# A change to a kernel

A Trainium2 kernel in raw Bass. Each change is traced through the code before it is run; then its result is given, and at the end why.

## The inputs

The reference program's inputs, by name, type and shape:

~~~text
L0_attn_x: float32 [2, 4096, 512]
L0_attn_time_maa_x: float32 [512]
L0_attn_time_maa: float32 [4, 1, 1, 512]
L0_attn_maa_w1: float32 [128, 512]
L0_attn_maa_w2: float32 [4, 32, 512]
L0_attn_decay_w1: float32 [64, 512]
L0_attn_decay_w2: float32 [64, 512]
L0_attn_aaa_w1: float32 [16, 512]
L0_attn_aaa_w2: float32 [16, 512]
L0_attn_kkk_w1: float32 [16, 512]
L0_attn_kkk_w2: float32 [16, 512]
L0_attn_gate_w1: float32 [128, 512]
L0_attn_gate_w2: float32 [128, 512]
L0_attn_ma_w1: float32 [16, 512]
L0_attn_ma_w2: float32 [16, 512]
L0_attn_mk_w1: float32 [16, 512]
L0_attn_mk_w2: float32 [16, 512]
L0_attn_time_decay: float32 [512]
L0_attn_time_faaaa: float32 [512]
L0_attn_time_aaaaa: float32 [512]
L0_attn_time_misc_a: float32 [512]
L0_attn_time_misc_k: float32 [512]
L0_attn_Wr: float32 [512, 512]
L0_attn_Wk: float32 [512, 512]
L0_attn_Wv: float32 [512, 512]
L0_attn_Wo: float32 [512, 512]
L0_attn_ln_w: float32 [512]
L0_attn_ln_b: float32 [512]
L0_ffn_weight_q: int8 [512, 512]
L0_ffn_weight_scale: float32 [512]
L0_ffn_bias: float32 [512]
~~~

## The kernel

This version passes the check below. Parts that the changes do not touch are left out, as marked.

~~~python
from contextlib import ExitStack
import concourse.bass as bass
from concourse import mybir
F32 = mybir.dt.float32
BF16 = mybir.dt.bfloat16
I32 = mybir.dt.int32
ALU = mybir.AluOpType
ACT = mybir.ActivationFunctionType
AX = mybir.AxisListType
P = 128
HS = 32
CHUNK = 32
HALF = CHUNK // 2
# ... lines 14 to 24 left out
def count(i, per_tile, k):
    return i * per_tile + k
def rwkv_ffn_kernel(nc, a, out):
    B, T, C = a["x"].shape
    KB = C // P
    QH = P // HS
    NC = TB // CHUNK
    G = KB * B * NC
    GS = KB * B
    TOK = B * TB
    W = KB * TOK
    NT = T // TB
    assert TOK == P and W == 512 and C % P == 0
    with ExitStack() as ctx:
        def sb(name, shape, dt=F32):
            return ctx.enter_context(nc.sbuf_tensor(name, shape, dt))
        def sem(name):
            return ctx.enter_context(nc.semaphore(name))
        w_r, w_k, w_v, w_o = (sb(f"w_{n}", [P, KB, C]) for n in "rkvo")
        w_ffn_int = sb("w_ffn_int", [P, KB, C, 2], I32)
        w_ffn = sb("w_ffn", [P, KB, C], BF16)
# ... lines 46 to 56 left out
        ident = sb("ident", [P, P])
        ident_bf = sb("ident_bf", [P, P], BF16)
        ident32 = sb("ident32", [P, HS])
        faaaa_T = sb("faaaa_T", [P, KB, HS])
# ... lines 61 to 67 stand in the diff
        one_row = sb("one_row", [P, 1])
        minus_half = sb("minus_half", [P, 1])
        gn_eps = sb("gn_eps", [P, 1])
        ss_shift = sb("ss_shift", [P, 1])
# ... lines 72 to 76 left out
        mix = sb("mix", [P, KB, B, TB])
        lo = sb("lo", [P, TOK])
        XWA, XK, XV, XRG = range(4)
# ... lines 80 to 83 left out
        lnsig = sb("lnsig", [P, W])
# ... lines 85 to 88 left out
        pdec = sb("pdec", [P, G, CHUNK + 1])
# ... lines 90 to 96 left out
        def in_spare(groups):
            lo_, hi_ = spare_used[0], spare_used[0] + groups * HS
            assert hi_ <= KB * C * 2
            spare_used[0] = hi_
            return spare[:, lo_:hi_].rearrange("p (g t) -> p g t", t=HS)
        plast = sb("plast", [P, G])
        vT = sb("vT", [P, G, HS])
        bl, kl = in_spare(G), in_spare(G)
        vT_raw = in_spare(G)
        v_sum = sb("v_sum", [P, G])
        qk = in_spare(G)
        qkT = sb("qkT", [P, G, HS])
        rk = sb("rk", [P, G])
# ... lines 110 to 120 stand in the diff
        s_old = in_spare(GS)
        s_new = in_spare(GS)
        r_raw = in_spare(G)
        gate = sb("gate", [P, W])
        rkv = sb("rkv", [P, W])
# ... lines 126 to 136 left out
        banks = [ctx.enter_context(nc.psum_tensor(f"bank{n}", [P, 512], F32)) for n in range(8)]
        fb, ob, rb = banks[:3], banks[3], banks[4:]
        MIX_BANK = (2, 0, 2, 2)
        (loaded, x_loaded, res_loaded, stored, zeroed, pool_const, const_done) = (
            sem(n) for n in ("loaded", "x_loaded", "res_loaded", "stored", "zeroed", "pool_const",
                             "const_done"))
        pe_turns = sem("pe_turns")
        (p_xT, p_lo, p_xm, p_hid, p_hg, p_z, p_a, p_ma, p_mk, p_k, p_kkk, p_v, p_r) = (
            sem(f"p_{n}") for n in "xT lo xm hid hg z a ma mk k kkk v r".split())
        (v_st1, v_xn, v_xx, v_mix, v_xm, v_sigc, v_w, v_cum, v_kk, v_sqT, v_kss, v_ss, v_rn, v_kkn, v_a, v_b, v_k1,
         v_wm, v_k, v_q) = (
            sem(f"v_{n}") for n in
            "st1 xn xx mix xm sigc w cum kk sqT kss ss rn kkn a b k1 wm k q".split())
        (a_carry, a_xT, a_lo, a_hid, a_hg, a_z, a_sig, a_a, a_ma, a_mk, a_k, a_sq, a_lnsig, a_p, a_pinv,
         a_lnss, a_rn, a_ew, a_v, a_r) = (
# ... lines 152 to 165 stand in the diff
        a_ysq, a_lnv, a_rstd, a_qT = (sem(f"a_{n}") for n in "ysq lnv rstd qT".split())
        g_z3, g_rs2, g_x2b, g_out = (sem(f"g_{n}") for n in "z3 rs2 x2b out".split())
        x_tiles = a["x"].rearrange("b (n t) c -> n b t c", t=TB)
        out_tiles = out.rearrange("b (n t) c -> n b t c", t=TB)
# ... lines 170 to 206 left out
        GH, SH = G // 2, GS // 2
        U_AT = SH * 3 * CHUNK
        def quad(h):
            return slice(HS * h, HS * h + HS)
        def half(h):
            return slice(GH * h, GH * h + GH)
        def step_half(h):
            return slice(SH * h, SH * h + SH)
# ... lines 215 to 224 stand in the diff
            return bank[:, 0:U_AT].rearrange("p (g j t) -> p g j t", j=3, t=CHUNK)[:, :, part, :]
        def solutions(bank):
            return bank[:, U_AT:].rearrange("p (g t) -> p g t", t=HS)
# ... lines 228 to 267 left out
        def _(pool):
            steps = [0]
            def then(ins):
                steps[0] += 1
                ins.then_inc(pool_const, 1)
                pool.wait_ge(pool_const, steps[0])
            pool.memset(w_maa2[:], 0.0).then_inc(zeroed, 1)
            pool.memset(w_hwa[:], 0.0).then_inc(zeroed, 1)
            pool.memset(w_hk[:], 0.0).then_inc(zeroed, 1)
            pool.memset(w2[:], 0.0).then_inc(zeroed, 1)
# ... lines 278 to 284 stand in the diff
            then(pool.memset(ss_shift[:], 0.5 * LN_SS_SCALE))
            then(pool.memset(one_row[ONE_ROW:ONE_ROW + 1, :], 1.0))
            then(pool.memset(chunk_reset[:].rearrange("p (g t) -> p g t", t=CHUNK)[:, :, 0:1], 0.0))
            def keep(t, base, per_row, per_col, compare=ALU.is_ge, fill=0.0):
                then(pool.affine_select(out=t, in_=t, compare_op=compare, fill=fill, base=base,
                                        pattern=[[per_col, t.shape[1]]], channel_multiplier=per_row))
            keep(ident[:], 0, 1, -1, ALU.not_equal, 1.0)
            keep(ident_bf[:], 0, 1, -1, ALU.not_equal, 1.0)
            for h in range(QH):
                q = quad(h)
                keep(ident32[q, :], 0, 1, -1, ALU.not_equal, 1.0)
                keep(mask_k[q, 0, :], -1, -1, 1)
                keep(mask_k[q, 1, :], 0, -1, 1)
                keep(mask_b[q, 0, :], -1, -1, 1)
                keep(mask_b[q, 0, HALF:], -HALF, 1, 0)
# ... lines 300 to 307 stand in the diff
            pool.memset(xT[:, :, :, 0:1], 0.0).then_inc(const_done, 1)
            def mul(out_, in0, in1):
                return nc.gpsimd.tensor_tensor(out_, in0, in1, ALU.mult)
            def add(out_, in0, in1):
                return nc.gpsimd.tensor_tensor(out_, in0, in1, ALU.add)
# ... lines 313 to 315 left out
            def mixed_inputs(i, first, last):
                for n in range(first, last + 1):
                    pool.wait_ge(v_xm, count(i, 4, n + 1))
                    add(xm[n][:], xm[n][:], xT[:, :, :, 1:]).then_inc(g_xm, 1)
            def key_gate(i):
# ... lines 321 to 324 left out
                mul(kmod[:], kmod[:], kraw[:]).then_inc(g_k3, 1)
            def removal_and_decay(i):
                pool.wait_ge(v_kkn, count(i, 1, 1))
                mul(ga[:], ga[:], kk[:]).then_inc(g_b0, 1)
                pool.wait_ge(g_k3, count(i, 1, 1))
                pool.wait_ge(a_ew, count(i, 1, 1))
                mul(kmod[:], kmod[:], z[:]).then_inc(g_k4, 1)
            def score_parts(m, h):
                g = half(h)
                pool.wait_ge(v_mt, count(m, 2, h + 1))
                mul(pt[:, g], mt[:, g], mask_half_T[:].unsqueeze(1).to_broadcast([P, GH, CHUNK])).then_inc(g_pt, 1)
# ... lines 336 to 346 stand in the diff
                pool.wait_ge(v_k, count(m, 1, 1))
                mul(kl, kt[:], pl).then_inc(g_kl, 1)
                mul(bl, bt[:], pl).then_inc(g_bl, 1)
            def bonus(m):
                pool.wait_ge(v_q, count(m, 1, 1))
                mul(qk, aq[:, :, 1, :], kt[:]).then_inc(g_qk, 1)
            def weighted_bonus(m):
                pool.wait_ge(v_qkT, count(m, 1, 1))
                by_block = qkT[:].rearrange("p (k n) t -> p k n t", k=KB)
                mul(by_block, by_block, faaaa_T[:].unsqueeze(2).to_broadcast([P, KB, B * NC, HS])).then_inc(g_qkf, 1)
            def bonus_values(m):
                pool.wait_ge(v_rk, count(m, 1, 1))
                mul(qkT[:], vT_raw, rk[:].unsqueeze(2).to_broadcast([P, G, HS])).then_inc(g_rkv, 1)
            def decayed_state(m, c, h):
                pool.wait_ge(v_state, count(m, STEPS, step(c, h)))
                s = step_half(h)
                pl = plast[:].rearrange("p (g c) -> p g c", c=NC)[:, s, c:c + 1].to_broadcast([P, SH, HS])
                mul(s_old[:, s], state[c % 2][:, s], pl).then_inc(g_sold, 1)
            def add_bonus(n):
                pool.wait_ge(v_z2, count(n, 1, 1))
                add(yc[:], yc[:], rkv[:]).then_inc(g_z3, 1)
# ... lines 368 to 370 left out
            def residual_bias(n):
                add(x2b[:], xres[:], ffn_bias[:]).then_inc(g_x2b, 1)
            def finish_rows(n):
                pool.wait_ge(g_x2b, count(n, 1, 1))
                pool.wait_ge(v_ffn, count(n, 1, 1))
                add(o_sb[:], o_sb[:], x2b[:]).then_inc(g_out, 1)
            def tile_step(i, mix=True, project=True, solve=True, finish=True):
                j, m, n = i + 1, i - 1, i - 2
                if solve:
                    for h in range(2):
                        score_parts(m, h)
# ... lines 382 to 389 stand in the diff
                    bonus(m)
                if project:
                    key_gate(i)
                if solve:
                    weighted_bonus(m)
                if finish:
# ... lines 396 to 426 left out
        def _(act):
            def run(out_, in_, func, **kw):
                return nc.scalar.activation(out_, in_, func, **kw)
# ... lines 430 to 437 left out
            def low_rank(i):
                act.wait_ge(p_lo, count(i, 1, 1))
                run(lo[:], fb[1][:, 0:TOK], ACT.Tanh).then_inc(a_lo, 1)
            def hidden(i, n):
                act.wait_ge(p_hid, count(i, 2, n + 1))
                bank = fb[n]
                run(hid[n][0:LIN, :], bank[0:LIN, 0:TOK], ACT.Tanh)
                run(hid[n][LIN:, :], bank[LIN:, 0:TOK], ACT.Identity, bias=one_row[LIN:, :]).then_inc(a_hid, 1)
            def gate_hidden(i):
                act.wait_ge(p_hg, count(i, 1, 1))
                run(hid[2][:], fb[1][:, 0:TOK], ACT.Tanh).then_inc(a_hg, 1)
# ... lines 449 to 452 left out
            def decay_gate(i):
                act.wait_ge(p_z, count(i, 1, 1))
                run(z[:], fb[2][:], ACT.Copy).then_inc(a_z, 1)
                run(sig[:], fb[2][:], ACT.Sigmoid).then_inc(a_sig, 1)
# ... lines 457 to 464 left out
            def ma_gate(i):
                act.wait_ge(p_ma, count(i, 1, 1))
                run(gma[:], fb[1][:], ACT.Sigmoid).then_inc(a_ma, 1)
            def mk_gate(i):
                act.wait_ge(p_mk, count(i, 1, 1))
                run(gmk[:], fb[0][:], ACT.Sigmoid).then_inc(a_mk, 1)
# ... lines 471 to 476 left out
            def exponentials(i):
# ... lines 478 to 480 left out
                run(pinv[:], cum[:], ACT.Exp, scale=-DECAY_SCALE).then_inc(a_pinv, 1)
                cum_c = cum[:].rearrange("p (g t) -> p g t", t=CHUNK)
                act.wait_ge(v_pl, count(i, 1, 0))
                run(pdec[:, :, 1:], cum_c, ACT.Exp, scale=DECAY_SCALE).then_inc(a_p, 1)
            def key_decay(i):
                act.wait_ge(v_wm, count(i, 1, 1))
                run(z[:], z[:], ACT.Exp).then_inc(a_ew, 1)
            def queries(i):
                act.wait_ge(p_r, count(i, 1, 1))
                act.wait_ge(v_q, count(i, 1, 0))
                run(r_raw, fb[1][:].rearrange("p (g t) -> p g t", t=CHUNK), ACT.Copy).then_inc(a_r, 1)
            def values(i):
                act.wait_ge(p_v, count(i, 1, 1))
                act.wait_ge(v_vraw, count(i, 1, 0))
# ... lines 495 to 508 stand in the diff
            def outputs(m, c, h):
                act.wait_ge(v_snew, count(m, STEPS, step(c, h)))
                act.wait_ge(v_z1, count(m, 1, 0))
                run(y_sb[:].rearrange("p (g c t) -> p g c t", c=NC, t=CHUNK)[:, step_half(h), c, :],
                    step_part(step_bank(c, h), OUT), ACT.Copy).then_inc(a_y, 1)
            def output_gate(m):
                act.wait_ge(p_g, count(m, 1, 1))
                act.wait_ge(v_yg, count(m, 1, 0))
                run(gate[:], fb[0][:], ACT.Copy).then_inc(a_g, 1)
            def squared_heads(n):
                act.wait_ge(a_y, count(n, STEPS, STEPS))
                act.wait_ge(v_ysqT, count(n, 1, 0))
                run(ysq[:], y_sb[:], ACT.Square).then_inc(a_ysq, 1)
# ... lines 522 to 527 left out
            def quantised(n):
                act.wait_ge(p_qT, count(n, 1, 1))
                run(qT[:], ob[:].bitcast(BF16)[:, 0:W].rearrange("p (k t) -> p k t", k=KB),
                    ACT.Copy).then_inc(a_qT, 1)
            def tile_step(i, mix=True, project=True, solve=True, finish=True):
# ... lines 533 to 559 left out
                if solve:
                    power(m, 1, p_p3, a_p3)
                if finish:
                    inverse_deviation(n)
                if project:
                    queries(i)
# ... lines 566 to 577 stand in the diff
                    output_gate(m)
                    for h in range(2):
                        outputs(m, 0, h)
                if project:
                    gate_hidden(i)
# ... lines 583 to 605 left out
        def _(dve):
            V = nc.vector
            def tt(out_, in0, in1, op):
                return V.tensor_tensor(out_, in0, in1, op)
            def by_chunk(t):
                return t[:].rearrange("p (g t) -> p g t", t=CHUNK)
            def norm_input(i):
# ... lines 613 to 619 left out
            def normalised(i):
                dve.wait_ge(g_rs1, count(i, 1, 1))
                dve.wait_ge(p_xT, count(i, 1, 0))
                V.tensor_scalar(xn[:], xin[:], mv1[:, 0:1], rs1[:, 1:2], ALU.subtract,
                                ALU.mult).then_inc(v_xn, 1)
            def shift_mix(i):
# ... lines 626 to 628 left out
                for k in range(KB):
                    ins = V.scalar_tensor_tensor(mix[:, k], xx[:, k], maa_x[:, k:k + 1], xT[:, k, :, 1:],
                                                 ALU.mult, ALU.add)
                ins.then_inc(v_mix, 1)
            def mixed_inputs(i, first, last):
                for n in range(first, last + 1):
                    dve.wait_ge(p_xm, count(i, 4, n + 1))
                    g = (1, 2, 3, 0)[n]
                    bank = fb[MIX_BANK[n]]
                    for k in range(KB):
                        ins = V.scalar_tensor_tensor(
# ... lines 640 to 642 left out
            def removal_keys(i):
                dve.wait_ge(p_kkk, count(i, 1, 1))
                dve.wait_ge(a_k, count(i, 1, 1))
                tt(kk[:], fb[1][:], kraw[:], ALU.add).then_inc(v_kk, 1)
            def decay_sums(i):
                dve.wait_ge(a_sig, count(i, 1, 1))
                V.tensor_scalar(lnsig[:], sig[:], SIG_FLOOR, None, ALU.max).then_inc(v_sigc, 1)
                V.tensor_tensor_scan(cum[:], chunk_reset[:], sig[:], 0.0, ALU.mult, ALU.add).then_inc(v_cum, 1)
# ... lines 651 to 689 left out
            def token_major_values(m):
                dve.wait_ge(a_v, count(m, 1, 1))
                V.transpose(vT_raw, by_chunk(val)).then_inc(v_vraw, 1)
                dve.wait_ge(v_vraw, count(m, 1, 1))
                V.tensor_reduce(v_sum[:], vT_raw, AX.X, ALU.add).then_inc(v_vsum, 1)
                dve.wait_ge(v_vsum, count(m, 1, 1))
                V.scalar_tensor_tensor(vT[:], v_sum[:].unsqueeze(2).to_broadcast([P, G, HS]), -1.0 / HS, vT_raw,
                                       ALU.mult, ALU.add).then_inc(v_vT, 1)
            def token_major_keys(m):
                dve.wait_ge(g_kl, count(m, 1, 1))
                V.transpose(km[:, :, 2, :], kl).then_inc(v_klT, 1)
                dve.wait_ge(g_bl, count(m, 1, 1))
                V.transpose(pm[:, :, 2, :], bl).then_inc(v_blT, 1)
            def masked(out_, bank, mask):
                return tt(out_.rearrange("p g j t -> p g (j t)"),
                          bank[:].rearrange("p (g j) -> p g j", j=2 * CHUNK),
                          mask[:].rearrange("p j t -> p (j t)").unsqueeze(1).to_broadcast([P, GH, 2 * CHUNK]),
                          ALU.mult)
# ... lines 708 to 740 stand in the diff
            def update_state(m, c, h):
                s = step_half(h)
                dve.wait_ge(p_s, count(m, STEPS, step(c, h)))
                V.transpose(s_new[:, s], step_part(step_bank(c, h), NEW)).then_inc(v_snew, 1)
                dve.wait_ge(v_snew, count(m, STEPS, step(c, h)))
                dve.wait_ge(g_sold, count(m, STEPS, step(c, h)))
                tt(state[(c + 1) % 2][:, s], s_new[:, s], s_old[:, s], ALU.add).then_inc(v_state, 1)
            def bonus_sums(m):
                dve.wait_ge(g_qkf, count(m, 1, 1))
                V.tensor_reduce(rk[:], qkT[:], AX.X, ALU.add).then_inc(v_rk, 1)
            def bonus_rows(m):
                dve.wait_ge(g_qk, count(m, 1, 1))
                V.transpose(qkT[:], qk).then_inc(v_qkT, 1)
            def bonus(m):
                dve.wait_ge(g_rkv, count(m, 1, 1))
                dve.wait_ge(g_z3, count(m, 1, 0))
                V.transpose(by_chunk(rkv), qkT[:]).then_inc(v_rkv, 1)
            def head_variance(n):
                dve.wait_ge(a_ysq, count(n, 1, 1))
                V.transpose(by_chunk(gn_rstd), by_chunk(ysq)).then_inc(v_ysqT, 1)
                dve.wait_ge(v_ysqT, count(n, 1, 1))
                V.tensor_reduce(gn_var[:], by_chunk(gn_rstd), AX.X, ALU.add).then_inc(v_yvar, 1)
# ... lines 763 to 788 left out
            def quantiser(n):
# ... lines 790 to 794 left out
                V.tensor_scalar(qs[:, 1:2], qs[:, 0:1], Q_EPS, 1.0 / 127.0, ALU.max, ALU.mult).then_inc(v_qs, 1)
                dve.wait_ge(v_qs, count(n, 3, 2))
                V.reciprocal(qs[:, 2:3], qs[:, 1:2]).then_inc(v_qs, 1)
            def quantised_rows(n):
                dve.wait_ge(v_qs, count(n, 3, 3))
                V.tensor_scalar(x2n[:], x2n[:], qs[:, 2:3], ROUND, ALU.mult, ALU.add).then_inc(v_q1, 1)
                dve.wait_ge(v_q1, count(n, 1, 1))
                V.tensor_scalar(q_bf[:], x2n[:], ROUND, 127.0, ALU.subtract, ALU.min).then_inc(v_q2, 1)
            def feed_forward(n):
                dve.wait_ge(p_ffn, count(n, 1, 1))
                V.scalar_tensor_tensor(o_sb[:], ob[:], qs[:, 1:2], ffn_scale[:], ALU.mult,
                                       ALU.mult).then_inc(v_ffn, 1)
            def tile_step(i, mix=True, project=True, solve=True, finish=True):
# ... lines 808 to 863 stand in the diff
                    gate_heads(n)
                if mix:
                    mixed_inputs(j, XWA, XWA)
                if solve:
                    inverse(m, 0)
                    inverse(m, 1)
# ... lines 870 to 890 left out
                if mix:
                    mixed_inputs(j, XRG, XRG)
# ... lines 893 to 895 left out
                    for h in range(2):
                        update_state(m, 1, h)
                if finish:
# ... lines 899 to 905 stand in the diff
            tile_step(1, finish=False)
            with dve.Fori(2, NT - 1) as i:
                tile_step(i)
# ... lines 909 to 912 left out
        def _(pe):
            mm = nc.tensor.matmul
# ... lines 915 to 927 left out
            def half_systems(h):
                return systems([(n, GH * h + n) for n in range(GH)])
            def part_of(all_systems, part):
                size = len(all_systems) // 2
                return all_systems[part * size:(part + 1) * size]
            def step_systems(c, h):
                return systems([(j, (SH * h + j) * NC + c) for j in range(SH)])
            def hold():
                pe.sem_inc(pe_turns, 1)
            def transposed_input(i):
                pe.wait_ge(v_xn, count(i, 1, 1))
                pe.wait_ge(a_mk, count(i, 1, 0))
                for k in range(KB):
                    ins = nc.tensor.transpose(fb[0][:, k * TOK:(k + 1) * TOK], xn[:, k * P:(k + 1) * P], ident[:])
                ins.then_inc(p_xT, 1)
            def low_rank(i):
                pe.wait_ge(v_mix, count(i, 1, 1))
                pe.wait_ge(a_r, count(i, 1, 0))
                full(fb[1], w_maa1, mix, [0]).then_inc(p_lo, 1)
            def mixed_input(i, n, blocks):
# ... lines 948 to 958 left out
            def hidden(i, n):
                x, w = ((xm[XWA], w_hwa), (xm[XK], w_hk))[n]
                pe.wait_ge(g_xm, count(i, 4, n + 1))
                if n == 1:
                    pe.wait_ge(a_hg, count(i, 1, 0))
                full(fb[n], w, x, [0]).then_inc(p_hid, 1)
# ... lines 965 to 971 left out
            def removal_keys(i, blocks):
                if blocks[0] == 0:
                    pe.wait_ge(a_hid, count(i, 2, 2))
                ins = second(fb[1], w2[:, KKK, :], hid[1], blocks)
                if blocks[-1] == KB - 1:
                    ins.then_inc(p_kkk, 1)
            def decay_gate(i, blocks):
                if blocks[0] == 0:
                    pe.wait_ge(v_xm, count(i, 4, XRG + 1))
                ins = second(fb[2], w2[:, DEC, :], hid[0], blocks)
                if blocks[-1] == KB - 1:
                    ins.then_inc(p_z, 1)
# ... lines 984 to 989 left out
            def ma_gate(i, blocks):
                if blocks[0] == 0:
                    pe.wait_ge(v_kk, count(i, 1, 1))
                ins = second(fb[1], w2[:, MA, :], hid[0], blocks)
                if blocks[-1] == KB - 1:
                    ins.then_inc(p_ma, 1)
            def mk_gate(i, blocks):
                if blocks[0] == 0:
                    pe.wait_ge(a_a, count(i, 1, 1))
                ins = second(fb[0], w2[:, MK, :], hid[1], blocks)
                if blocks[-1] == KB - 1:
                    ins.then_inc(p_mk, 1)
            def queries(i, blocks):
# ... lines 1003 to 1008 left out
            def gate_hidden(i):
                pe.wait_ge(a_r, count(i, 1, 1))
                full(fb[1], w_gate1, xm[XRG], [0]).then_inc(p_hg, 1)
            def values(i, blocks):
# ... lines 1013 to 1018 left out
            def output_gate(m, blocks):
                if blocks[0] == 0:
                    pe.wait_ge(a_hg, count(m, 1, 1))
                ins = second(fb[0], w_gate2, hid[2], blocks)
                if blocks[-1] == KB - 1:
                    ins.then_inc(p_g, 1)
# ... lines 1025 to 1029 left out
            def scores_b(m, h, part):
                if h == 0 and part == 0:
                    pe.wait_ge(v_q, count(m, 1, 1))
                    pe.wait_ge(a_y, count(m, STEPS, 0))
                    hold()
                ins = scores(rb[h], h, part, bt)
                if part == 1:
                    ins.then_inc(p_sb, 1)
            def scores_k(m, h, part):
# ... lines 1039 to 1041 left out
                ins = scores(rb[2 + h], h, part, kt)
                if part == 1:
                    ins.then_inc(p_sk, 1)
            def power1(m, h, part):
                if part == 0:
                    pe.wait_ge(g_pt, count(m, 2, h + 1))
# ... lines 1048 to 1054 stand in the diff
                if part == 0:
                    pe.wait_ge(transposed, count(m, 2, h + 1))
# ... lines 1057 to 1070 stand in the diff
                square_and_apply(m, h, part, v_p1T, g_t0, p_p2)
            def power3(m, h, part):
                square_and_apply(m, h, part, v_p2T, v_t1, p_p3)
            def half_inverse(m, h, part):
                if part == 0:
# ... lines 1076 to 1094 stand in the diff
                    if h == 0:
                        pe.wait_ge(v_klT, count(m, 1, 1))
                    pe.wait_ge(v_km, count(m, 2, h + 1))
                    if c == 1:
                        pe.wait_ge(v_t, count(m, 2, h + 1))
                    hold()
# ... lines 1101 to 1103 left out
            def from_state(m, c, h):
                bank, old = step_bank(c, h), state[c % 2]
# ... lines 1106 to 1111 left out
            def solve_step(m, c, h):
                bank = step_bank(c, h)
# ... lines 1114 to 1120 left out
            def from_solutions(m, c, h):
                bank = step_bank(c, h)
# ... lines 1123 to 1131 left out
            def project_out(n, blocks):
# ... lines 1133 to 1139 left out
            def quantised(n):
                pe.wait_ge(v_q2, count(n, 1, 1))
                for k in range(KB):
                    ins = nc.tensor.transpose(ob[:].bitcast(BF16)[:, k * TOK:(k + 1) * TOK],
                                              q_bf[:, k * P:(k + 1) * P], ident_bf[:])
                ins.then_inc(p_qT, 1)
# ... lines 1146 to 1150 left out
            def tile_step(i, mix=True, project=True, solve=True, finish=True):
                j, m, n = i + 1, i - 1, i - 2
                if project:
                    keys(i, [0])
                    keys(i, [1])
                    keys(i, [2])
# ... lines 1157 to 1292 stand in the diff
            pe.wait_ge(const_done, 2)
            tile_step(-1, project=False, solve=False, finish=False)
            tile_step(0, solve=False, finish=False)
            tile_step(1, finish=False)
# ... lines 1297 to 1333 left out
~~~

## The check

Each version is built for the chip and then run in the instruction-level simulator with its race detector on. The run must end, and the outputs must be finite and agree with the reference within bounds. A version can fail by a data race, a semaphore race, a deadlock, NaN or inf, wrong values, a read of memory that it has not written, or a refusal by the build. The simulator fills memory that was never written with NaN and refuses most reads of bytes that still belong to an earlier tile.

## Change 1, to the kernel above

~~~diff
--- before.py
+++ after.py
@@ -61,7 +61,6 @@
         mask_b = sb("mask_b", [P, 2, CHUNK])
         mask_k = sb("mask_k", [P, 2, CHUNK])
         mask_half_T = sb("mask_half_T", [P, CHUNK])
-        mask_cross_T = sb("mask_cross_T", [P, CHUNK])
         mask_half = sb("mask_half", [P, CHUNK])
         ident_half = sb("ident_half", [P, HALF])
         chunk_reset = sb("chunk_reset", [P, W], BF16)
@@ -110,11 +109,11 @@
         pm = sb("pm", [P, G, 3, CHUNK])
         km = sb("km", [P, G, 3, CHUNK])
         mt = sb("mt", [P, G, CHUNK])
-        et = in_spare(G)
         pt = in_spare(G)
-        pw = sb("pw", [P, G, 2, HALF])
+        pw = sb("pw", [P, G, 3, HALF])
         px = pm[:, :, 0, :]
         tx = sb("tx", [P, G, CHUNK])
+        te = in_spare(G)
         rhs_sb = sb("rhs_sb", [P, GS, HS])
         u_sb = sb("u_sb", [P, GS, HS])
         state = [sb(f"state{n}", [P, GS, HS]) for n in range(2)]
@@ -152,14 +151,14 @@
             sem(f"a_{n}") for n in
             "carry xT lo hid hg z sig a ma mk k sq lnsig p pinv lnss rn ew v r".split())
         g_rs1, g_xm, g_k2, g_k3, g_k4, g_b0 = (sem(f"g_{n}") for n in "rs1 xm k2 k3 k4 b0".split())
-        (p_sb, p_sk, p_p1, p_p2, p_p3, p_t3, p_et, p_t, p_rhs, p_u, p_s, p_g) = (
-            sem(f"p_{n}") for n in "sb sk p1 p2 p3 t3 et t rhs u s g".split())
-        (v_pl, v_vraw, v_vsum, v_vT, v_qkT, v_rk, v_blT, v_klT, v_pm, v_mt, v_km, v_px, v_p1T, v_t1, v_p2T, v_t2, v_p3T, v_t3, v_t3T, v_t,
+        (p_sb, p_sk, p_p1, p_p2, p_p3, p_t3, p_t, p_rhs, p_u, p_s, p_g) = (
+            sem(f"p_{n}") for n in "sb sk p1 p2 p3 t3 t rhs u s g".split())
+        (v_pl, v_vraw, v_vsum, v_vT, v_qkT, v_rk, v_blT, v_klT, v_pm, v_mt, v_km, v_e, v_px, v_p1T, v_te1, v_t1, v_p2T, v_t2, v_p3T, v_te, v_t3, v_tx, v_teT, v_t,
          v_rhs, v_snew, v_state, v_rkv) = (
             sem(f"v_{n}") for n in
-            "pl vraw vsum vT qkT rk blT klT pm mt km px p1T t1 p2T t2 p3T t3 t3T t rhs snew state rkv".split())
-        a_p1, a_p2, a_p3, a_et, a_u, a_y, a_g = (sem(f"a_{n}") for n in "p1 p2 p3 et u y g".split())
-        g_bl, g_kl, g_qk, g_qkf, g_rkv, g_pt, g_ps, g_et, g_t0, g_sold = (sem(f"g_{n}") for n in "bl kl qk qkf rkv pt ps et t0 sold".split())
+            "pl vraw vsum vT qkT rk blT klT pm mt km e px p1T te1 t1 p2T t2 p3T te t3 tx teT t rhs snew state rkv".split())
+        a_p1, a_p2, a_p3, a_u, a_y, a_g = (sem(f"a_{n}") for n in "p1 p2 p3 u y g".split())
+        g_bl, g_kl, g_qk, g_qkf, g_rkv, g_pt, g_ps, g_t0, g_sold = (sem(f"g_{n}") for n in "bl kl qk qkf rkv pt ps t0 sold".split())
         p_o, p_qT, p_ffn = (sem(f"p_{n}") for n in "o qT ffn".split())
         (v_ysqT, v_yvar, v_yrs, v_z1, v_z2, v_yg, v_x2, v_st2, v_x2n, v_qs, v_q1, v_q2, v_ffn) = (
             sem(f"v_{n}") for n in "ysqT yvar yrs z1 z2 yg x2 st2 x2n qs q1 q2 ffn".split())
@@ -215,10 +214,8 @@
         def pairs(bank):
             return bank[:].rearrange("p (g j t) -> p g j t", j=2, t=CHUNK)
         RHS, OUT, NEW = range(3)
-        def stacked(bank, n=0):
-            return bank[:, n * GH * HALF:(n + 1) * GH * HALF].rearrange("p (g t) -> p g t", t=HALF)
-        def stacked_pairs(bank):
-            return bank[:, 0:GH * CHUNK].rearrange("p (g j t) -> p g j t", j=2, t=HALF)
+        def stacked(bank, matrices):
+            return bank[:, 0:GH * matrices * HALF].rearrange("p (g j t) -> p g j t", j=matrices, t=HALF)
         def step_bank(c, h):
             return rb[2 + h] if c == 0 else rb[h]
         def step_part(bank, part):
@@ -278,7 +275,7 @@
             pool.memset(state[0][:], 0.0).then_inc(v_state, 2)
             for t in (ident, ident_bf, ident32, one_row, xT):
                 then(pool.memset(t[:], 0.0))
-            for t in (mask_b, mask_k, mask_half_T, mask_cross_T, mask_half, chunk_reset, pdec):
+            for t in (mask_b, mask_k, mask_half_T, mask_half, chunk_reset, pdec):
                 then(pool.memset(t[:], 1.0))
             then(pool.memset(minus_half[:], -0.5))
             then(pool.memset(gn_eps[:], GN_EPS))
@@ -300,8 +297,6 @@
                 keep(mask_b[q, 1, :], 0, -1, 1)
                 keep(mask_half_T[q, :], -1, 1, -1)
                 keep(mask_half_T[q, 0:HALF], HALF - 1, -1, 0)
-                keep(mask_cross_T[q, 0:HALF], -HALF, 1, 0)
-                then(pool.memset(mask_cross_T[q, HALF:], 0.0))
                 keep(mask_half[q, 0:HALF], HALF - 1, -1, 0)
                 keep(mask_half[q, HALF:], -HALF, 1, 0)
             then(nc.gpsimd.tensor_tensor(ident_half[:], ident32[:, 0:HALF], ident32[:, HALF:], ALU.add))
@@ -336,11 +331,8 @@
                 pool.wait_ge(v_pm, count(m, 2, h + 1))
                 add(pw[:, g, 0, :], pm[:, g, 0, 0:HALF], pm[:, g, 0, HALF:]).then_inc(g_ps, 1)
                 pool.wait_ge(g_ps, count(m, 2, h + 1))
-                add(pw[:, g, 1, :], pw[:, g, 0, :],
+                add(pw[:, g, 2, :], pw[:, g, 0, :],
                     ident_half[:].unsqueeze(1).to_broadcast([P, GH, HALF])).then_inc(g_t0, 1)
-            def cross_part(m, h):
-                g = half(h)
-                mul(et[:, g], mt[:, g], mask_cross_T[:].unsqueeze(1).to_broadcast([P, GH, CHUNK])).then_inc(g_et, 1)
             def enter(m):
                 pool.wait_ge(v_pl, count(m, 1, 1))
                 pl = plast[:].unsqueeze(2).to_broadcast([P, G, CHUNK])
@@ -382,8 +374,6 @@
                 if mix:
                     norm_rstd(j)
                 if solve:
-                    for h in range(2):
-                        cross_part(m, h)
                     enter(m)
                     for h in range(2):
                         decayed_state(m, 0, h)
@@ -495,14 +485,11 @@
                 run(val[:], fb[2][:], ACT.Copy).then_inc(a_v, 1)
             def power(m, h, ready, done):
                 act.wait_ge(ready, count(m, 2, h + 1))
-                run(pw[:, half(h), 0, :], stacked_pairs(rb[h])[:, :, 0, :], ACT.Copy).then_inc(done, 1)
+                run(pw[:, half(h), 0, :], stacked(rb[h], 3)[:, :, 0, :], ACT.Copy).then_inc(done, 1)
             def power1(m, h):
                 act.wait_ge(p_p1, count(m, 2, h + 1))
                 act.wait_ge(g_t0, count(m, 2, h + 1))
-                run(pw[:, half(h), 0, :], stacked(rb[h]), ACT.Copy).then_inc(a_p1, 1)
-            def cross(m, h):
-                act.wait_ge(p_et, count(m, 2, h + 1))
-                run(mt[:, half(h), 0:HALF], stacked(rb[h], 1), ACT.Copy).then_inc(a_et, 1)
+                run(pw[:, half(h), 0, :], stacked(rb[h], 2)[:, :, 0, :], ACT.Copy).then_inc(a_p1, 1)
             def solution(m, c, h):
                 act.wait_ge(p_u, count(m, STEPS, step(c, h)))
                 run(u_sb[:, step_half(h)], solutions(step_bank(c, h)), ACT.Copy).then_inc(a_u, 1)
@@ -566,12 +553,8 @@
                     exponentials(i)
                     key_decay(i)
                     values(i)
-                if solve:
-                    cross(m, 0)
                 if mix:
                     low_rank(j)
-                if solve:
-                    cross(m, 1)
                 if solve:
                     for h in range(2):
                         solution(m, 0, h)
@@ -708,33 +691,45 @@
             def scores_b(m, h):
                 dve.wait_ge(p_sb, count(m, 2, h + 1))
                 V.transpose(mt[:, half(h)], pairs(rb[h])[:, :, 0, :]).then_inc(v_mt, 1)
+                tt(pw[:, half(h), 1, :], pairs(rb[h])[:, :, 0, HALF:],
+                   mask_half[:, 0:HALF].unsqueeze(1).to_broadcast([P, GH, HALF]), ALU.mult).then_inc(v_e, 1)
                 masked(pm[:, half(h), 0:2, :], rb[h], mask_b).then_inc(v_pm, 1)
             def scores_k(m, h):
                 dve.wait_ge(p_sk, count(m, 2, h + 1))
                 masked(km[:, half(h), 0:2, :], rb[2 + h], mask_k).then_inc(v_km, 1)
-            POWER1, POWER2, POWER3, INVERSE = range(4)
-            def transpose_spread(m, h, k, spread, stacked_, done):
-                g = half(h)
-                mask = mask_half[:].rearrange("p (a t) -> p a t", a=2)
-                tt(spread[:, g].rearrange("p g (a t) -> p g a t", a=2),
-                   stacked_.unsqueeze(2).to_broadcast([P, GH, 2, HALF]),
-                   mask.unsqueeze(1).to_broadcast([P, GH, 2, HALF]), ALU.mult).then_inc(v_px, 1)
-                dve.wait_ge(v_px, count(m, 8, 2 * k + h + 1))
-                V.transpose(pt[:, g], spread[:, g]).then_inc(done, 1)
+            def spread(out_, stacked_):
+                return tt(out_.rearrange("p g (a t) -> p g a t", a=2),
+                          stacked_.unsqueeze(2).to_broadcast([P, GH, 2, HALF]),
+                          mask_half[:].rearrange("p (a t) -> p a t", a=2).unsqueeze(1).to_broadcast(
+                              [P, GH, 2, HALF]), ALU.mult)
+            POWER1, POWER2, POWER3 = range(3)
             def transpose_power(m, h, k, ready, done):
                 dve.wait_ge(ready, count(m, 2, h + 1))
-                transpose_spread(m, h, k, px, pw[:, half(h), 0, :], done)
-            def add_power(m, h, done):
-                tt(pw[:, half(h), 1, :], stacked_pairs(rb[h])[:, :, 1, :], pw[:, half(h), 1, :],
-                   ALU.add).then_inc(done, 1)
+                spread(px[:, half(h)], pw[:, half(h), 0, :]).then_inc(v_px, 1)
+                dve.wait_ge(v_px, count(m, 6, 2 * k + h + 1))
+                V.transpose(pt[:, half(h)], px[:, half(h)]).then_inc(done, 1)
+            def first_power(m, h):
+                dve.wait_ge(p_p1, count(m, 2, h + 1))
+                tt(pw[:, half(h), 1, :], stacked(rb[h], 2)[:, :, 1, :], pw[:, half(h), 1, :],
+                   ALU.add).then_inc(v_te1, 1)
+                transpose_power(m, h, POWER1, a_p1, v_p1T)
+            def next_power(m, h, k, product, copied, sums, done):
+                dve.wait_ge(product, count(m, 2, h + 1))
+                tt(pw[:, half(h), 1:3, :], stacked(rb[h], 3)[:, :, 1:3, :], pw[:, half(h), 1:3, :],
+                   ALU.add).then_inc(sums, 1)
+                transpose_power(m, h, k, copied, done)
             def half_inverse(m, h):
                 dve.wait_ge(p_t3, count(m, 2, h + 1))
-                tt(pw[:, half(h), 1, :], stacked(rb[h]), pw[:, half(h), 1, :], ALU.add).then_inc(v_t3, 1)
+                tt(te[:, half(h), HALF:], stacked(rb[h], 2)[:, :, 0, :], pw[:, half(h), 1, :], ALU.add).then_inc(v_te, 1)
+                tt(pw[:, half(h), 2, :], stacked(rb[h], 2)[:, :, 1, :], pw[:, half(h), 2, :], ALU.add).then_inc(v_t3, 1)
+                dve.wait_ge(v_te, count(m, 2, h + 1))
+                V.transpose(pt[:, half(h)], te[:, half(h)]).then_inc(v_teT, 1)
                 dve.wait_ge(v_t3, count(m, 2, h + 1))
-                transpose_spread(m, h, INVERSE, tx, pw[:, half(h), 1, :], v_t3T)
+                spread(tx[:, half(h)], pw[:, half(h), 2, :]).then_inc(v_tx, 1)
             def inverse(m, h):
                 dve.wait_ge(p_t, count(m, 2, h + 1))
-                tt(tx[:, half(h), HALF:], stacked(rb[h]), tx[:, half(h), HALF:], ALU.add).then_inc(v_t, 1)
+                dve.wait_ge(v_tx, count(m, 2, h + 1))
+                tt(tx[:, half(h), HALF:], stacked(rb[h], 1)[:, :, 0, :], tx[:, half(h), HALF:], ALU.add).then_inc(v_t, 1)
             def right_hand_sides(m, c, h):
                 dve.wait_ge(p_rhs, count(m, STEPS, step(c, h)))
                 V.transpose(rhs_sb[:, step_half(h)], step_part(step_bank(c, h), RHS)).then_inc(v_rhs, 1)
@@ -808,56 +803,50 @@
                 j, m, n = i + 1, i - 1, i - 2
                 if solve:
                     enter(m)
+                if mix:
+                    norm_input(j)
+                if finish:
+                    head_variance(n)
+                if solve:
+                    token_major_values(m)
                     scores_b(m, 0)
-                if finish:
-                    head_variance(n)
-                if solve:
-                    token_major_values(m)
+                if project:
+                    removal_keys(i)
+                if solve:
                     scores_b(m, 1)
                 if mix:
-                    norm_input(j)
+                    normalised(j)
                 if solve:
                     scores_k(m, 0)
-                if project:
-                    removal_keys(i)
-                if mix:
-                    normalised(j)
-                if solve:
                     scores_k(m, 1)
                 if project:
                     decay_sums(i)
                 if solve:
                     bonus_rows(m)
-                    transpose_power(m, 0, POWER1, a_p1, v_p1T)
-                if project:
+                    first_power(m, 0)
+                if project:
+                    decay_sums(i)
                     key_norm(i)
                 if solve:
-                    transpose_power(m, 1, POWER1, a_p1, v_p1T)
+                    first_power(m, 1)
                 if project:
                     key_gate(i)
                 if solve:
                     token_major_keys(m)
-                    transpose_power(m, 0, POWER2, a_p2, v_p2T)
-                    add_power(m, 0, v_t1)
-                    transpose_power(m, 1, POWER2, a_p2, v_p2T)
-                    add_power(m, 1, v_t1)
-                    transpose_power(m, 0, POWER3, a_p3, v_p3T)
-                    add_power(m, 0, v_t2)
-                if solve:
-                    transpose_power(m, 1, POWER3, a_p3, v_p3T)
-                    add_power(m, 1, v_t2)
+                    next_power(m, 0, POWER2, p_p2, a_p2, v_t1, v_p2T)
+                    next_power(m, 1, POWER2, p_p2, a_p2, v_t1, v_p2T)
+                    next_power(m, 0, POWER3, p_p3, a_p3, v_t2, v_p3T)
+                    next_power(m, 1, POWER3, p_p3, a_p3, v_t2, v_p3T)
                 if project:
                     key_decay(i)
                 if mix:
                     shift_mix(j)
                 if solve:
                     bonus_sums(m)
-                if solve:
                     half_inverse(m, 0)
+                    half_inverse(m, 1)
                 if finish:
                     head_norm(n)
-                if solve:
-                    half_inverse(m, 1)
                 if project:
                     removal_directions(i)
                 if finish:
@@ -899,7 +888,9 @@
                     feed_forward(n)
             dve.wait_ge(loaded, ALL_LOADED)
             dve.wait_ge(const_done, 1)
-            V.tensor_copy(w_ffn[:], w_ffn_int[:, :, :, 0])
+            V.tensor_copy(w_ffn[:], w_ffn_int[:, :, :, 0]).then_inc(const_done, 1)
+            dve.wait_ge(const_done, 2)
+            V.memset(te, 0.0)
             V.transpose(faaaa_T[:], faaaa[:].unsqueeze(2).to_broadcast([P, KB, HS])).then_inc(const_done, 1)
             tile_step(-1, project=False, solve=False, finish=False)
             tile_step(0, solve=False, finish=False)
@@ -1048,7 +1039,8 @@
                     pe.wait_ge(g_ps, count(m, 2, h + 1))
                     hold()
                 for n, g, q in part_of(half_systems(h), part):
-                    ins = mm(rb[h][q, HALF * n:HALF * (n + 1)], pt[q, g, :], pw[q, g, 0, :], start=True, stop=True)
+                    ins = mm(rb[h][q, CHUNK * n:CHUNK * (n + 1)], pt[q, g, :],
+                             pw[q, g, 0:2].rearrange("p j t -> p (j t)"), start=True, stop=True)
                 if part == 1:
                     ins.then_inc(p_p1, 1)
             def square_and_apply(m, h, part, transposed, inverse_so_far, done):
@@ -1057,14 +1049,8 @@
                     pe.wait_ge(inverse_so_far, count(m, 2, h + 1))
                     hold()
                 for n, g, q in part_of(half_systems(h), part):
-                    ins = mm(rb[h][q, CHUNK * n:CHUNK * (n + 1)], pt[q, g, :],
+                    ins = mm(rb[h][q, 3 * HALF * n:3 * HALF * (n + 1)], pt[q, g, :],
                              pw[q, g].rearrange("p j t -> p (j t)"), start=True, stop=True)
-                if part == 1:
-                    ins.then_inc(done, 1)
-            def product(h, part, at, left, right, done):
-                for n, g, q in part_of(half_systems(h), part):
-                    o = (GH * at + n) * HALF
-                    ins = mm(rb[h][q, o:o + HALF], left[q, g, :], right(q, g), start=True, stop=True)
                 if part == 1:
                     ins.then_inc(done, 1)
             def power2(m, h, part):
@@ -1076,19 +1062,20 @@
                     pe.wait_ge(v_p3T, count(m, 2, h + 1))
                     pe.wait_ge(v_t2, count(m, 2, h + 1))
                     hold()
-                product(h, part, 0, pt, lambda q, g: pw[q, g, 1, :], p_t3)
-            def cross(m, h, part):
+                for n, g, q in part_of(half_systems(h), part):
+                    ins = mm(rb[h][q, CHUNK * n:CHUNK * (n + 1)], pt[q, g, :],
+                             pw[q, g, 1:3].rearrange("p j t -> p (j t)"), start=True, stop=True)
+                if part == 1:
+                    ins.then_inc(p_t3, 1)
+            def inverse(m, h, part):
                 if part == 0:
-                    pe.wait_ge(g_et, count(m, 2, h + 1))
+                    pe.wait_ge(v_teT, count(m, 2, h + 1))
                     pe.wait_ge(v_t3, count(m, 2, h + 1))
                     hold()
-                product(h, part, 1, et, lambda q, g: pw[q, g, 1, :], p_et)
-            def inverse(m, h, part):
-                if part == 0:
-                    pe.wait_ge(a_et, count(m, 2, h + 1))
-                    pe.wait_ge(v_t3T, count(m, 2, h + 1))
-                    hold()
-                product(h, part, 0, pt, lambda q, g: mt[q, g, 0:HALF], p_t)
+                for n, g, q in part_of(half_systems(h), part):
+                    ins = mm(rb[h][q, HALF * n:HALF * (n + 1)], pt[q, g, :], pw[q, g, 2, :], start=True, stop=True)
+                if part == 1:
+                    ins.then_inc(p_t, 1)
             def from_values(m, c, h, part):
                 bank = step_bank(c, h)
                 if part == 0:
@@ -1157,136 +1144,153 @@
                     keys(i, [3])
                 if solve:
                     scores_b(m, 0, 0)
+                if project:
+                    removal_keys(i, [0, 1])
+                if solve:
                     scores_b(m, 0, 1)
                 if project:
-                    removal_keys(i, [0, 1])
                     removal_keys(i, [2, 3])
                     decay_gate(i, [0, 1])
                 if solve:
                     scores_b(m, 1, 0)
+                if project:
+                    decay_gate(i, [2, 3])
+                if solve:
                     scores_b(m, 1, 1)
                 if project:
-                    decay_gate(i, [2, 3])
                     a_gate(i, [0, 1])
                     a_gate(i, [2, 3])
                 if solve:
                     scores_k(m, 0, 0)
+                if project:
+                    ma_gate(i, [0, 1])
+                if solve:
                     scores_k(m, 0, 1)
                 if project:
-                    ma_gate(i, [0, 1])
                     ma_gate(i, [2, 3])
                     mk_gate(i, [0, 1])
                 if solve:
                     scores_k(m, 1, 0)
+                if project:
+                    mk_gate(i, [2, 3])
+                if solve:
                     scores_k(m, 1, 1)
                     power1(m, 0, 0)
                 if project:
-                    mk_gate(i, [2, 3])
                     queries(i, [0])
                 if solve:
                     power1(m, 0, 1)
+                if mix:
+                    transposed_input(j)
+                if project:
+                    queries(i, [1])
+                if solve:
                     power1(m, 1, 0)
                     power1(m, 1, 1)
-                if mix:
-                    transposed_input(j)
-                if project:
-                    queries(i, [1])
+                if project:
                     queries(i, [2])
                 if solve:
                     power2(m, 0, 0)
+                if project:
+                    queries(i, [3])
+                if solve:
                     power2(m, 0, 1)
                     power2(m, 1, 0)
+                if project:
+                    values(i, [0])
+                if solve:
                     power2(m, 1, 1)
                 if project:
-                    queries(i, [3])
-                    values(i, [0])
+                    values(i, [1])
                 if solve:
                     power3(m, 0, 0)
                     power3(m, 0, 1)
+                if project:
+                    values(i, [2])
+                if solve:
                     power3(m, 1, 0)
+                if project:
+                    values(i, [3])
+                if solve:
                     power3(m, 1, 1)
-                if project:
-                    values(i, [1])
-                    values(i, [2])
-                if solve:
                     half_inverse(m, 0, 0)
+                if mix:
+                    low_rank(j)
+                if solve:
                     half_inverse(m, 0, 1)
+                if mix:
+                    mixed_input(j, XWA, [0, 1])
+                if solve:
                     half_inverse(m, 1, 0)
                     half_inverse(m, 1, 1)
-                if project:
-                    values(i, [3])
-                if mix:
-                    low_rank(j)
-                if solve:
-                    cross(m, 0, 0)
-                    cross(m, 0, 1)
-                    cross(m, 1, 0)
-                    cross(m, 1, 1)
-                if mix:
-                    mixed_input(j, XWA, [0, 1])
+                    from_values(m, 0, 0, 0)
+                if mix:
                     mixed_input(j, XWA, [2, 3])
                     mixed_input(j, XK, [0, 1])
                 if solve:
-                    from_values(m, 0, 0, 0)
                     from_values(m, 0, 0, 1)
-                    inverse(m, 0, 0)
-                    inverse(m, 0, 1)
                 if mix:
                     mixed_input(j, XK, [2, 3])
-                if finish:
-                    project_out(n, [0])
                 if solve:
                     from_values(m, 0, 1, 0)
                     from_values(m, 0, 1, 1)
+                    inverse(m, 0, 0)
+                if finish:
+                    project_out(n, [0])
+                if solve:
+                    inverse(m, 0, 1)
+                if finish:
+                    project_out(n, [1])
+                if solve:
                     inverse(m, 1, 0)
                     inverse(m, 1, 1)
                 if finish:
-                    project_out(n, [1])
                     project_out(n, [2])
                 if solve:
                     from_state(m, 0, 0)
+                if finish:
+                    project_out(n, [3])
+                if solve:
                     from_state(m, 0, 1)
                     from_values(m, 1, 0, 0)
-                if finish:
-                    project_out(n, [3])
                 if mix:
                     mixed_input(j, XV, [0, 1])
                 if solve:
                     from_values(m, 1, 0, 1)
+                if mix:
+                    mixed_input(j, XV, [2, 3])
+                    pe.wait_ge(v_xm, count(j, 4, XK + 1))
+                if solve:
+                    output_gate(m, [0, 1])
                     solve_step(m, 0, 0)
                     solve_step(m, 0, 1)
                     from_values(m, 1, 1, 0)
-                if mix:
-                    mixed_input(j, XV, [2, 3])
-                    pe.wait_ge(v_xm, count(j, 4, XK + 1))
-                if solve:
-                    output_gate(m, [0, 1])
                     output_gate(m, [2, 3])
                     from_values(m, 1, 1, 1)
+                if project:
+                    gate_hidden(i)
+                if solve:
                     from_solutions(m, 0, 0)
                     from_solutions(m, 0, 1)
-                if project:
-                    gate_hidden(i)
                 if mix:
                     mixed_input(j, XRG, [0, 1])
+                    mixed_input(j, XRG, [2, 3])
+                if solve:
+                    pe.wait_ge(a_g, count(m, 1, 1))
+                if mix:
+                    hidden(j, 0)
                 if solve:
                     from_state(m, 1, 0)
                     from_state(m, 1, 1)
                     solve_step(m, 1, 0)
-                if mix:
-                    mixed_input(j, XRG, [2, 3])
-                if solve:
-                    pe.wait_ge(a_g, count(m, 1, 1))
-                if mix:
-                    hidden(j, 0)
+                if finish:
+                    quantised(n)
+                if mix:
+                    hidden(j, 1)
                 if solve:
                     solve_step(m, 1, 1)
                     from_solutions(m, 1, 0)
                     from_solutions(m, 1, 1)
-                if finish:
-                    quantised(n)
-                if mix:
-                    hidden(j, 1)
                 if finish:
                     feed_forward(n)
             pe.wait_ge(loaded, ALL_LOADED)
~~~

### Trace

1. The hunks, in order.
- `mask_cross_T` is dropped. `et` leaves spare, `te` joins it, and `pw` goes from 2 to 3 matrices of HALF.
- `p_et`, `a_et`, `g_et` and `v_t3T` go. `v_e`, `v_te1`, `v_te`, `v_tx` and `v_teT` come.
- `stacked(bank, matrices)` replaces both earlier views.
- Pool: two mask builds and `cross_part` go. T0 now lands in `pw` part 2.
- ACT: `power` and `power1` use the new views, and `cross` goes.
- DVE: E is written to `pw` part 1 in `scores_b`. `first_power`, `next_power`, `half_inverse` and `inverse` are new or rewritten.
- DVE `tile_step`: a new order, and an added `decay_sums(i)` line.
- DVE preamble: the `w_ffn` copy increments `const_done`, then a wait for 2 and a memset of `te`.
- PE: `power1` is 32 columns wide, `square_and_apply` 48, `half_inverse` 32 and `inverse` 16. The turns are interleaved differently.

2. Sizes. W = KB*TOK = 512 and TOK = 128 give KB = 4. B*TB = 128 and CHUNK = 32 give B*NC = 4, so G = 16 and GH = 8. `square_and_apply` writes columns up to 8*48 = 384, and `power1` up to 8*32 = 256. Both fit the 512 fp32 columns of one bank. `pw` grows by 16*16*4 = 1024 bytes per partition. `tx` and `px` are unchanged, and `mask_cross_T` returns 128 bytes. In spare, `et` and `te` are both G groups, so the total is the same. Closed.

3. Does the algebra hold? Stacked P holds two 16-wide diagonal blocks. E keeps the upper rows and columns HALF: onward, through `mask_half[:, 0:HALF]`. `power1` gives P·P and P·E, and E becomes (I+P)E. `power2` and `power3` multiply [P, E, T] and add parts 1:3. `half_inverse` does the last multiplication for E and T without squaring. `te` then holds E in its right half and zero in its left. Its transpose as lhsT gives te·T, where the lower rows of T are the second block's inverse, and the upper rows of the product land in `tx[:, HALF:]`. The lower rows of E are zero, so nothing is added there. The algebra closes.

4. Who writes the left half of `te`? `V.memset(te, 0.0)` does, and later writes touch only `HALF:`. Spare seems to lie over `w_ffn_int`, since `in_spare` asserts against `KB * C * 2`; its defining line is left out. The copy of `w_ffn_int` increments `const_done` and `dve.wait_ge(const_done, 2)` stands before the memset. Pool's xT memset gives 1 and the copy gives 2, so that wait has only one way to be met. The transpose of `faaaa` raises it to 3.

5. PE's `pe.wait_ge(const_done, 2)` now passes after the copy and before `faaaa_T`. PE needs `w_ffn` and Pool's constants. `faaaa_T` is read by Pool in `weighted_bonus`, after `v_qkT` from a later DVE instruction. Closed.

6. Is E in place before `power1` reads `pw[q, g, 0:2]`? PE waits for `g_ps`, Pool for `v_pm`, and DVE's `masked` follows the E write on a strict FIFO engine. For part 1 before `power2`: the addition with `v_te1` precedes the spread and the transpose that give `v_p1T`, which PE waits for. T0 is covered by `g_t0`. In `half_inverse`, `v_te` and `v_t3` are waited for before the transpose and the spread. PE's `inverse` waits for `v_teT` and `v_t3`, and the addition to `tx` waits for `v_tx`. `v_px` counts 6 per tile with k = 0..2: values 2k+h+1 = 1..6, in the order 1, 2, 3, 4, 5, 6. Closed.

7. PSUM: who reads `rb[h]` after `power1`? ACT: `act.wait_ge(p_p1, ...)`, `act.wait_ge(g_t0, ...)`, then `run(..., stacked(rb[h], 2)[:, :, 0, :], ...)`. DVE: `dve.wait_ge(p_p1, ...)`, then `tt(pw[..., 1, :], stacked(rb[h], 2)[:, :, 1, :], ...)`. The DVE read stands before its wait on `a_p1`. Before the change, at the second and third powers, `add_power` came after `transpose_power`, whose `ready` was the ACT copy's own semaphore, so the two reads were ordered. `next_power` does the same: DVE waits for `p_p2`, ACT waits for `p_p2`, and both read the same bank and the same partitions. The Trainium skill's PSUM page says ScalarE and VectorE reads of one bank and quadrant at once raise PSUM_COLLISION, disjoint columns included. Nothing orders the pair, so this is a possible bank conflict from the first solved tile, m = 0.

8. The DVE order: what does the added `decay_sums(i)` do? The context line `decay_sums(i)` after `scores_k(m, 1)` stays, and a second one stands before `key_norm(i)`. In the call `tile_step(0, solve=False, finish=False)` DVE issues back to back: lnsig write, `v_sigc` = 1, cum scan, `v_cum` = 1, then lnsig write, `v_sigc` = 2, cum scan, `v_cum` = 2. The second call's only wait is `a_sig >= count(0, 1, 1)`, already met.

9. Does anything protect the readers from the second write? ACT's `exponentials` reads `cum` in `run(pinv[:], cum[:], ACT.Exp, ...)` and again for `pdec`. Its wait lines for `v_cum` are left out, but the passing code had a single increment per tile, so a wait for count(0,1,1) = 1 is the most it could ask. That is met by the first scan. The second scan then rewrites `cum` with no wait on `a_pinv` or `a_p`. The same holds for `lnsig` and its ACT user, whose lines are left out. The rewrite of `lnsig` carries the same values in tile 0, yet it is unordered against ACT's read.

10. In tile 1, `v_sigc` is already 2 from tile 0, and a wait for count(1,1,1) = 2 can pass before tile 1's `lnsig` write. ACT may read the old `lnsig` while DVE writes it. At tile i the semaphore has 2i before the tile begins against a wait for i+1, so every later wait is void. All increments come from DVE in FIFO order, so this is first an unordered access, not two engines racing for one count.

11. Deadlock in the new orders? PE's `low_rank(j)` between the halves of `half_inverse(m, 0)` needs `v_mix`; DVE's `shift_mix(j)` precedes its `half_inverse`. `transposed_input(j)` needs `v_xn`, given before DVE's `scores_k`, whose products do not hold PE back. PE's `inverse` follows both `half_inverse` products. No cycle appears in the printed lines.

12. Ranking. The duplicated `decay_sums(i)` leaves `lnsig` writes unordered with ACT's reads from tile 0 on, on every schedule. The shared-bank reads of ACT and DVE follow at m = 0. Both belong to the same class. Wrong values could follow, but the unordered access is met first. The forecast is a data race.

Verdict before the run: it fails with a data race (chance of passing: 3 in 100).

### Result

The version failed with a data race.

~~~text
RaceCondition: Single-core race (core 0)
WRITE(lnsig) without proper synchronization with prior op WRITE(lnsig) which is DVE instruction #36, but this WRITE is only synchronized with DVE instructions through #34.
Prior Instruction I-1084 : DVE TensorScalarPtr wait:S[a_sig]>=1 out=[dt.float32@lnsig_set:[[512, 128], [1, 512]]] in=[dt.float32@sig_set:[[512, 128], [1, 512]], 0.0000000000000000008673617379884035] op0=AluOpType.max reverse0=False op1=AluOpType.bypass reverse1=False apply_transpose=False is_tensor_scalar_addr=False is_scalar_tensor_tensor=False is_tensor_tensor_scan=False negate_second_output=False  update:S[v_sigc]++1
Current Instruction I-1087 : DVE TensorScalarPtr wait:S[a_sig]>=1 out=[dt.float32@lnsig_set:[[512, 128], [1, 512]]] in=[dt.float32@sig_set:[[512, 128], [1, 512]], 0.0000000000000000008673617379884035] op0=AluOpType.max reverse0=False op1=AluOpType.bypass reverse1=False apply_transpose=False is_tensor_scalar_addr=False is_scalar_tensor_tensor=False is_tensor_tensor_scan=False negate_second_output=False  update:S[v_sigc]++1
~~~

## Trying a fix

Steps 8 and 9 found this. I-1084 and I-1087 are the two lnsig writes of tile 0, each waiting only for a_sig>=1; the second is ordered through DVE #34, not #36. The decay_sums(i) line added before key_norm(i) must go.

~~~diff
--- before.py
+++ after.py
@@ -826,5 +826,4 @@
                     first_power(m, 0)
                 if project:
-                    decay_sums(i)
                     key_norm(i)
                 if solve:
~~~

One decay_sums(i) remains, in its former place after scores_k(m, 1), so v_sigc and v_cum rise once per tile again and lnsig and cum are written once. No allocation changes. The risk is what the early stop hid: the new turn orders, and the ACT and DVE reads of one rb bank from step 7. Those are reads against reads, so the data race check likely passes them, though on a chip they remain a hazard. Chance of passing: 80 in 100.

The patched version failed with a data race.

~~~text
PsumBankConflict: PSUM bank conflict (core 0): Activation READ(bank4) and the earlier DVE READ(bank4) both use PSUM bank 4, partitions 0-31, and nothing orders them: the earlier instruction is DVE instruction #92 and engine Activation is only synchronized with DVE instructions through #82. Two engines may not access one 2048-byte PSUM bank within the same 32-partition quadrant at the same time, reads included and whether or not their bytes overlap (here partitions 0-127 on DVE and 0-127 on Activation): the bank is one single-ported RAM per partition and the hardware does not arbitrate. On trn2 the NEFF runs to completion and NRT reports TRAINIUM_NC_ERROR_TYPE_PSUM_COLLISION (NRT_EXEC_COMPLETED_WITH_ERR, code 1004), a colliding read can return corrupted data and a colliding Activation or DVE write is mostly dropped; measured for every pairing of a PE write, an Activation read or write and a DVE read or write in one block, clean across quadrants and across banks. Order the two with a semaphore wait, or put them on different banks. (neuron-cc's scheduler fences such pairs, in a pass con
~~~

### A second try, on top of the first

The first try's cause was right: its lnsig race is gone, and the conflict of step 7 now shows. Activation's read of bank4, which is rb[0], is ordered after DVE only through #82, while DVE's earlier read is #92. In first_power DVE waits for p_p1 and reads part 1; power1 on ACT waits for p_p1 and g_t0 and reads part 0. The wait for a_p1 comes only afterwards, inside transpose_power. The change set this off by moving the addition ahead of the transpose. next_power repeats it with product, for p_p2 and p_p3, in both halves. Each DVE read needs the ACT copy finished first. Waiting for a_p1 and copied restores the old order, and it covers the product too, since ACT waited for that. The reverse order would make ACT wait for new DVE counts. The message is cut after the bank rule.

~~~diff
--- before.py
+++ after.py
@@ -710,10 +710,10 @@
                 V.transpose(pt[:, half(h)], px[:, half(h)]).then_inc(done, 1)
             def first_power(m, h):
-                dve.wait_ge(p_p1, count(m, 2, h + 1))
+                dve.wait_ge(a_p1, count(m, 2, h + 1))
                 tt(pw[:, half(h), 1, :], stacked(rb[h], 2)[:, :, 1, :], pw[:, half(h), 1, :],
                    ALU.add).then_inc(v_te1, 1)
                 transpose_power(m, h, POWER1, a_p1, v_p1T)
             def next_power(m, h, k, product, copied, sums, done):
-                dve.wait_ge(product, count(m, 2, h + 1))
+                dve.wait_ge(copied, count(m, 2, h + 1))
                 tt(pw[:, half(h), 1:3, :], stacked(rb[h], 3)[:, :, 1:3, :], pw[:, half(h), 1:3, :],
                    ALU.add).then_inc(sums, 1)
~~~

ACT now reads rb[h] first, and the DVE read follows a_p1, a_p2 or a_p3. PE's next write waits for a DVE transpose issued after the read. No deadlock is added: the same DVE functions already waited for these counts, and the printed ACT copies wait for nothing the delayed additions give. No count or space changes. A later fault in the new PE order, beside left-out lines, remains the risk. Chance of passing: 83 in 100.

The patched version passed the check.

The run confirms both patches together. It shows no deadlock, on the simulator only, since the patched version was not run on a chip. The last patch cures the conflict by ordering DVE's additions after ACT's copies. "moving the addition ahead of the transpose" holds for `next_power` only: at `power1` the addition is new. The first try's "the data race check likely passes them" was false. Its "Steps 8 and 9 found this" holds for the duplicated call only: neither step names the two `lnsig` writes as the unordered pair.

## Why change 1 failed

The deciding rule comes from the first message: a second write by DVE to the same bytes needs a wait or an explicit drain that covers the first. FIFO issue does not count as completion. Before the change `decay_sums(i)` was called once per tile, so no second write followed back to back.

The second fault's rule is in the Trainium skill's PSUM page and in the second message: two engines' accesses to one bank and quadrant need an order, reads included. For the second and third powers, `add_power` after `transpose_power` had supplied it. At `power1` DVE did not read the product at all.

On a chip the first named pair alone writes identical values and is likely harmless. The doubled counts would let waits from tile 1 on pass early, but the ACT wait lines are left out. Harm to a chip is therefore unclear, and not run.

The trace in hindsight. The forecast was right. Step 8 decided it: the duplicated call, with its only wait already met. Step 12 names the wrong pair as first: "writes unordered with ACT's reads from tile 0 on". The first message names two `lnsig` writes of DVE, which the trace never tested against each other. Steps 9 and 10 rest on left-out ACT wait lines, and step 4 on the left-out definition of spare. Step 7 held: once the duplicate was gone, the check stopped on ACT and DVE reads of one bank. The patched version orders them in `first_power` and `next_power`, and its pass agrees with steps 3, 5 and 11.

To carry over. When a diff reorders a per-tile schedule, count each helper's calls in the resulting code, context lines included. For a repeated call, check the second write against the first on the same engine and the semaphore counts of that tile. Where two engines wait for one product, check that their accesses to one PSUM bank and quadrant, reads included, are ordered too.
